# A change to a kernel

A Trainium2 kernel in Tile. Each change is traced through the code before it is run; then its result is given, and at the end why.

## The inputs

From the reference program:

~~~python
kernel_name = 'mk_gnn_resnorm_d1_gnn_r8_3e2c7a'
_drawn_inputs = setup_inputs
def setup_inputs(seed: int=0):
    np.random.seed(seed)
    _w = jnp.asarray
    def _rec_inputs():
        import jax
        import jax.numpy as jnp
        _gk = jax.random.key(seed)
        x = -0.000202 + 1 * jax.random.normal(jax.random.fold_in(_gk, 1), (12500, 128), jnp.float32)
        _s = jax.random.randint(jax.random.fold_in(_gk, 2), (200000,), 0, 12500, jnp.int32)
        _d = jax.random.randint(jax.random.fold_in(_gk, 3), (200000,), 0, 12500, jnp.int32)
        _loop = jnp.arange(12500, dtype=jnp.int32)
        src = jnp.concatenate([_s, _d, _loop])
        dst = jnp.concatenate([_d, _s, _loop])
        _o = jnp.argsort(dst, stable=True)
        src = src[_o]
        dst = dst[_o]
        return (x, src, dst)
    x, src, dst = _rec_inputs()
    def _L0_gnn_setup():
        import jax, jax.numpy as jnp
        import numpy as np
        N_NODES = 6250
        N_EDGES = 100000
        DIM = 128
        ATTN_DIM = 64
        key = jax.random.key(seed)
        ks = jax.random.split(key, 8)
        X = jax.random.normal(ks[0], (N_NODES, DIM), dtype=jnp.float32)
        edge_index = jax.random.randint(ks[1], (2, N_EDGES), 0, N_NODES, dtype=jnp.int64)
        s = 1.0 / np.sqrt(DIM)
        sa = 1.0 / np.sqrt(ATTN_DIM)
        Wq = jax.random.uniform(ks[2], (DIM, ATTN_DIM), jnp.float32, -s, s)
        Wk = jax.random.uniform(ks[3], (DIM, ATTN_DIM), jnp.float32, -s, s)
        Wphi = jax.random.uniform(ks[4], (ATTN_DIM,), jnp.float32, -sa, sa)
        Wy_w = jax.random.uniform(ks[5], (DIM, DIM), jnp.float32, -s, s)
        Wy_b = jax.random.uniform(ks[6], (DIM,), jnp.float32, -s, s)
        We = jax.random.uniform(ks[7], (ATTN_DIM, DIM), jnp.float32, -sa, sa)
        return {'X': X, 'edge_index': edge_index, 'Wq': Wq, 'Wk': Wk, 'Wphi': Wphi, 'Wy_w': Wy_w, 'Wy_b': Wy_b, 'We': We}
    _L0_gnn_all = _L0_gnn_setup()
    _L0_gnn_in = {k: v for k, v in _L0_gnn_all.items() if k in ('Wq', 'Wk', 'Wphi', 'Wy_w', 'Wy_b', 'We')}
    del _L0_gnn_all
    return {'x': x, 'src': src, 'dst': dst, 'L0_gnn_Wq': _L0_gnn_in['Wq'], 'L0_gnn_Wk': _L0_gnn_in['Wk'], 'L0_gnn_Wphi': _L0_gnn_in['Wphi'], 'L0_gnn_Wy_w': _L0_gnn_in['Wy_w'], 'L0_gnn_Wy_b': _L0_gnn_in['Wy_b'], 'L0_gnn_We': _L0_gnn_in['We']}
def setup_inputs(seed=0):
    import zlib
    import numpy as np
    out = dict(_drawn_inputs(seed))
    spreads = {}
    factors = {}
    for name, (base, spread) in spreads.items():
        noise = np.random.default_rng([zlib.crc32(name.encode()), seed]).standard_normal(out[name].shape)
        drawn = base * np.exp(spread * noise) if base else spread * noise
        out[name] = jnp.asarray(drawn.astype(out[name].dtype))
    for name, factor in factors.items():
        out[name] = (out[name] * factor).astype(out[name].dtype)
    return out
~~~

## The kernel

This version passes the check below. Parts that the changes do not touch are left out, as marked.

~~~python
from contextlib import ExitStack
import concourse.bass as bass
import concourse.tile as tile
from concourse import bass_isa, mybir
from concourse.masks import make_identity
from concourse._compat import with_exitstack
F32 = mybir.dt.float32
BF16 = mybir.dt.bfloat16
I32 = mybir.dt.int32
AF = mybir.ActivationFunctionType
ALU = mybir.AluOpType
AX = mybir.AxisListType
PSUM = bass.MemoryType.PSUM
DRAM = bass.MemoryType.DRAM
P = 128
EPS = 1e-5
G = 4
DEEP = 12
TAIL = 9
SOON = 8
COLS = 21
LOOPS = (77, 110)
NCB = 7
ENDS = (4, 2, 1)
FAR = 256.0
NONE = -1.0e30
BEYOND = 1 << 30
CH = 1024
PAD = float.fromhex("0x1.fffffep+0")
KEY0 = 1 << 29
SPLIT = (
    ((0, 128),),
    ((32, 64), (64, 128), (0, 32)),
    ((64, 128), (0, 64)),
    ((96, 128), (0, 96)),
)
N_ACC = 2
GROUP = 6
BODY = 48
CHUNK = 7
def gnn_resnorm(tc, x, src, dst, wq, wk, wphi, wy, wyb, we, out):
    nc = tc.nc
    with tc.tile_pool(name="flag", bufs=1) as fp:
        flag = fp.tile([1, 1], I32, name="flag")
        one_pass(tc, x, src, dst, wq, wk, wphi, wy, wyb, we, out, flag)
        bad = nc.values_load(flag, min_val=0, max_val=1)
        with tc.If(bad > 0):
            general(tc, x, src, dst, wq, wk, wphi, wy, wyb, we, out)
def symmetry(nc, pool, mps, ka, kb, tmp, src, dst, nodes, ident, iota, row, bad):
    E = src.shape[0]
    C = ka.shape[1]
    LC = C.bit_length() - 1
    LP = P.bit_length() - 1
    n = E // P
    rem = E - n * P
    W = n + 1 if rem else n
    assert C == 2**LC and P == 2**LP and W < C and nodes <= 1 << 14
    for t, s in ((ka, src), (kb, dst)):
        i = t.bitcast(I32)
        nc.sync.dma_start(out=i[:, :n], in_=s[0 : n * P].rearrange("(p f) -> p f", p=P))
        if rem:
            nc.vector.memset(i[:, n : n + 1], 0)
            nc.sync.dma_start(out=i[:rem, n : n + 1], in_=s[n * P : E].unsqueeze(1))
    yield
    for c in range(0, W, CH):
        m = min(CH, W - c)
        s, d = ka.bitcast(I32)[:, c : c + m], kb.bitcast(I32)[:, c : c + m]
        lo, hi, eq = tmp[0].bitcast(I32)[:, :m], tmp[1].bitcast(I32)[:, :m], tmp[2][:, :m]
        nc.vector.tensor_tensor(lo, s, d, ALU.min)
        yield
        nc.vector.tensor_tensor(hi, s, d, ALU.max)
        yield
        nc.vector.tensor_tensor(eq, s, d, ALU.is_equal)
        yield
        nc.vector.tensor_tensor(s, s, d, ALU.is_lt)
        yield
        nc.vector.tensor_scalar(lo, lo, 15, KEY0, op0=ALU.logical_shift_left, op1=ALU.bitwise_or)
        yield
        nc.vector.scalar_tensor_tensor(
            lo, hi, 1, lo, op0=ALU.logical_shift_left, op1=ALU.bitwise_or
        )
        yield
        nc.vector.tensor_tensor(lo, lo, s, ALU.bitwise_or)
        yield
        nc.vector.scalar_tensor_tensor(
            ka[:, c : c + m], eq, PAD, tmp[0][:, :m], op0=ALU.mult, op1=ALU.max
        )
        yield
    nc.vector.memset(ka[:, W:], PAD)
    rowi = pool.tile([P, 1], I32, name="rowi")
    nc.vector.tensor_copy(rowi, row)
    biti = pool.tile([P, LP], I32, name="biti")
    for b in range(LP):
        nc.vector.tensor_scalar(
            biti[:, b : b + 1], rowi, b, 1, op0=ALU.logical_shift_right, op1=ALU.bitwise_and
        )
    sgn = pool.tile([P, LP], F32, name="sgn")
    nc.vector.tensor_scalar(sgn, biti, -2.0, 1.0, op0=ALU.mult, op1=ALU.add)
    turn = pool.tile([P, LP + 1], F32, name="turn")
    nc.vector.tensor_copy(turn[:, 0:1], sgn[:, 0:1])
    nc.vector.tensor_copy(turn[:, LP : LP + 1], sgn[:, LP - 1 : LP])
    nc.vector.tensor_tensor(turn[:, 1:LP], sgn[:, 0 : LP - 1], sgn[:, 1:LP], ALU.mult)
    yield
    cur, nxt = ka, kb
    def up(d):
        nonlocal cur, nxt
        i = cur.rearrange("p (c s d) -> p c s d", s=2, d=d)
        o = nxt.rearrange("p (c s d) -> p c s d", s=2, d=d)
        for s, op in enumerate((ALU.min, ALU.max)):
            nc.vector.tensor_tensor(o[:, :, s, :], i[:, :, 0, :], i[:, :, 1, :], op)
            yield
        cur, nxt = nxt, cur
    def both_ways(d, k):
        nonlocal cur, nxt
        pat = "p (b w c s d) -> p b w c s d"
        i = cur.rearrange(pat, w=2, s=2, d=d, c=2**k // (2 * d))
        o = nxt.rearrange(pat, w=2, s=2, d=d, c=2**k // (2 * d))
        for w in range(2):
            for s in range(2):
                op = ALU.max if s != w else ALU.min
                nc.vector.tensor_tensor(
                    o[:, :, w, :, s, :], i[:, :, w, :, 0, :], i[:, :, w, :, 1, :], op
                )
            yield
        cur, nxt = nxt, cur
    def transposed():
        nonlocal cur, nxt
        for c in range(0, C, 4 * P):
            pt = mps.tile([P, 512], F32, name="mps")
            for j in range(4):
                nc.tensor.transpose(
                    pt[:, j * P : (j + 1) * P], cur[:, c + j * P : c + (j + 1) * P], ident
                )
            nc.scalar.copy(nxt[:, c : c + 4 * P], pt)
            yield
        cur, nxt = nxt, cur
    for k in range(1, LC):
        for j in reversed(range(k)):
            yield from both_ways(2**j, k)
    for k in range(LC, LC + LP + 1):
        for c in range(0, C, C // 2):
            v = cur[:, c : c + C // 2]
            nc.scalar.activation(v, v, AF.Copy, scale=turn[:, k - LC : k - LC + 1])
            yield
        if k > LC:
            yield from transposed()
            for j in reversed(range(k - LC)):
                yield from up(2**j)
            yield from transposed()
        for j in reversed(range(LC)):
            yield from up(2**j)
    ki = cur.bitcast(I32)
    nk = C // CH
    follow = pool.tile([P, 1], I32, name="follow")
    nc.sync.dma_start(out=follow[0 : P - 1, :], in_=ki[1:P, 0:1])
    nc.sync.dma_start(out=follow[P - 1 : P, :], in_=ki[P - 1 : P, C - 1 : C])
    one = pool.tile([P, 1], I32, name="one")
    nc.vector.memset(one, 1)
    ups = pool.tile([P, nk], F32, name="ups")
    for c in range(nk):
        t = tmp[0].bitcast(I32)
        nc.vector.tensor_tensor(
            t, ki[:, c * CH : (c + 1) * CH], one.to_broadcast([P, CH]), ALU.bitwise_and
        )
        yield
        nc.vector.tensor_reduce(ups[:, c : c + 1], t, AX.X, ALU.add)
        yield
    tot = pool.tile([P, 1], F32, name="tot")
    nc.vector.tensor_reduce(tot, ups, AX.X, ALU.add)
    nc.vector.tensor_scalar(tot, tot, 2.0, -float(C), op0=ALU.mult, op1=ALU.add)
    lower = pool.tile([P, P], F32, name="lower")
    nc.vector.tensor_scalar(lower, iota, row[:, 0:1], None, op0=ALU.is_gt)
    yield
    pt = mps.tile([P, 512], F32, name="mps")
    nc.tensor.matmul(pt[:, 0:1], lhsT=lower, rhs=tot, start=True, stop=True)
    run = pool.tile([P, nk + 1], F32, name="run")
    nc.vector.tensor_copy(run[:, 0:1], pt[:, 0:1])
    yield
    off = pool.tile([P, nk], F32, name="off")
    for c in range(nk):
        a = c * CH
        di, d1, s = tmp[0].bitcast(I32), tmp[1], tmp[2]
        nc.vector.tensor_tensor(
            di, ki[:, a : a + CH], one.to_broadcast([P, CH]), ALU.bitwise_and
        )
        yield
        nc.vector.tensor_tensor(d1, di, one.to_broadcast([P, CH]), ALU.subtract)
        yield
        nc.vector.tensor_tensor_scan(s, di, d1, run[:, c : c + 1], op0=ALU.add, op1=ALU.add)
        yield
        nc.vector.tensor_copy(run[:, c + 1 : c + 2], s[:, CH - 1 : CH])
        m = CH if c < nk - 1 else CH - 1
        nc.vector.tensor_tensor(
            di[:, :m], ki[:, a : a + m], ki[:, a + 1 : a + 1 + m], ALU.bitwise_xor
        )
        if m < CH:
            nc.vector.tensor_tensor(di[:, m:], ki[:, C - 1 : C], follow, ALU.bitwise_xor)
        yield
        nc.vector.scalar_tensor_tensor(d1, di, 1.5, s, op0=ALU.is_gt, op1=ALU.mult)
        yield
        nc.vector.tensor_reduce(
            off[:, c : c + 1], d1, AX.X, ALU.max, apply_absolute_value=True
        )
        yield
    nc.vector.tensor_reduce(bad, off, AX.X, ALU.max)
    yield
@with_exitstack
def one_pass(ctx, tc, x, src, dst, wq, wk, wphi, wy, wyb, we, out, flag):
    nc = tc.nc
    N, D = x.shape
    A = wq.shape[1]
    E = src.shape[0]
    R = D + A + 1
    PITCH = 256
    NB = -(-N // P)
    NFULL = N // P
    LAST = N - NFULL * P
    NCH = NB // NCB
# ... lines 219 to 224 left out
    SQ = COLS * P
    SHARE = SQ + LOOPS[0]
    FIRST = E - P * SHARE
    NA = -(-FIRST // P)
    rem = FIRST - (NA - 1) * P
    NBA = -(-NA // P)
    NT = NA + P * COLS
    assert NA % P > 1 and LOOPS[1] < P
    def window(first, m):
        y = ((first + m / 2) * N / E - P // 2) / 32 + 0.5
        assert min(y % 1, 1 - y % 1) > 2e-4 or m <= P
        return max(0, min((NB * P - P) // 32, int(y // 1)))
    FULL = P * E / (E - N)
    SHIFT = 0.5
# ... lines 239 to 249 left out
    NG = len(groups)
    const = ctx.enter_context(tc.tile_pool(name="const", bufs=1))
    idxp = ctx.enter_context(tc.tile_pool(name="idxp", bufs=2))
    xp = ctx.enter_context(tc.tile_pool(name="xp", bufs=3))
    nump = ctx.enter_context(tc.tile_pool(name="nump", bufs=2))
    wk1 = ctx.enter_context(tc.tile_pool(name="wk1", bufs=2))
    wk2 = ctx.enter_context(tc.tile_pool(name="wk2", bufs=3))
    qwp = ctx.enter_context(tc.tile_pool(name="qwp", bufs=8))
    qp = ctx.enter_context(tc.tile_pool(name="qp", bufs=8))
    accp = ctx.enter_context(tc.tile_pool(name="accp", bufs=8))
    bps = ctx.enter_context(tc.tile_pool(name="bps", bufs=1, space=PSUM))
    xps = ctx.enter_context(tc.tile_pool(name="xps", bufs=1, space=PSUM))
    qps = ctx.enter_context(tc.tile_pool(name="qps", bufs=1, space=PSUM))
    dps = ctx.enter_context(tc.tile_pool(name="dps", bufs=2, space=PSUM))
    aps = ctx.enter_context(tc.tile_pool(name="aps", bufs=2, space=PSUM))
    mps = ctx.enter_context(tc.tile_pool(name="mps", bufs=1, space=PSUM))
    ctx.enter_context(tc.manual_schedule())
    idx_rows = {}
    def load_idx(b):
# ... lines 269 to 271 left out
        rs = idxp.tile([P, P], I32, name="rs")
        rd = idxp.tile([P, P + 1], I32, name="rd")
        ra = rd[:, 0:P]
        if full < P:
            ra = idxp.tile([P, P], I32, name="ra")
# ... lines 277 to 290 left out
    ident = const.tile([P, P], F32, name="ident")
    make_identity(nc, ident)
    iota = const.tile([P, P], F32, name="iota")
    nc.gpsimd.iota(iota, pattern=[[1, P]], base=0, channel_multiplier=0,
                   allow_small_or_imprecise_dtypes=True)
    row = const.tile([P, 1], F32, name="row")
    nc.gpsimd.iota(row, pattern=[[0, 1]], base=0, channel_multiplier=1,
                   allow_small_or_imprecise_dtypes=True)
    isrc = const.tile([P, (NBA + COLS) * P], I32, name="isrc")
    rows = const.tile([P, (NBA + COLS) * P], BF16, name="rows")
    none = const.tile([P, NBA * P + NT - NA], BF16, name="none")
    NOA = NBA * P
    def place(t):
        if t < NA:
            return t, t % P, t // P, t
        p, c = divmod(t - NA, COLS)
        return NOA + c * P + p, p, NBA + c, NOA + t - NA
    def spread_src(b, f):
        pt = mps.tile([P, 512], F32, name="mps")
        nc.tensor.transpose(pt[:, 0:P], f, ident)
        nc.vector.tensor_copy(isrc[:, b * P : (b + 1) * P], pt[:, 0:P])
    def spread_row(b, r):
        pt = mps.tile([P, 512], F32, name="mps")
        nc.tensor.transpose(pt[:, 0:P], r, ident)
        if b < NBA:
            to = none[:, b * P : (b + 1) * P]
        else:
            to = none[:, NOA:].rearrange("p (t c) -> p t c", c=COLS)[:, :, b - NBA]
        nc.vector.tensor_scalar(to, pt[:, 0:P], 0.0, NONE, op0=ALU.is_equal, op1=ALU.mult)
        nc.scalar.copy(rows[:, b * P : (b + 1) * P], r)
    base = const.tile([P, NBA + COLS], F32, name="base")
    least = const.tile([P, NBA + COLS], F32, name="least")
    most = const.tile([P, NBA + COLS], F32, name="most")
    firsts = const.tile([P, NBA], F32, name="firsts")
    falls = const.tile([P, NBA + 1], F32, name="falls")
    def prep_idx(b):
        rs, rd, ra = idx_rows.pop(b)
        f = idxp.tile([P, P], F32, name="f")
# ... lines 329 to 331 left out
        eq = idxp.tile([P, P], F32, name="eq")
        nc.vector.tensor_tensor(eq, rs, rd[:, 0:P], ALU.is_equal)
        rise = idxp.tile([P, P], F32, name="rise")
# ... lines 335 to 339 left out
        da = idxp.tile([P, P], I32, name="da")
# ... lines 341 to 343 left out
        r = idxp.tile([P, P], F32, name="r")
# ... lines 345 to 352 left out
    def check_idx(b, ra):
        n = min(P, NA - b * P)
        brow = idxp.tile([1, P], F32, name="brow")
# ... lines 356 to 363 left out
        pt = mps.tile([P, 512], F32, name="mps")
# ... lines 365 to 367 left out
        if b == NBA - 1:
            f = idxp.tile([P, P], F32, name="f")
# ... lines 370 to 377 left out
    bufs = [const.tile([P, G, PITCH], F32, name=f"xe{i}") for i in range(DEEP)]
    def gather(g):
        t0, m = groups[g]
        xe = bufs[g % DEEP]
        for j in range(m):
            k = place(t0 + j)[0]
            nc.gpsimd.indirect_dma_start(
                out=xe[:, j, 0:D], out_offset=None, in_=x,
                in_offset=bass.IndirectOffsetOnAxis(ap=isrc[:, k : k + 1], axis=0),
            )
    for g in range(DEEP):
        gather(g)
    ka = const.tile([P, 4 * CH], F32, name="ka")
    kb = const.tile([P, 4 * CH], F32, name="kb")
    tmp = [const.tile([P, CH], F32, name=f"tmp{i}") for i in range(3)]
    wins = const.tile([P, 2 * A + D], F32, name="wins")
    nc.scalar.dma_start(out=wins[:, 0:A], in_=wk)
    nc.scalar.dma_start(out=wins[:, A : 2 * A], in_=wq)
    phi = const.tile([P, A + 1], F32, name="phi")
    nc.scalar.dma_start(out=phi[:, 0:A], in_=wphi.partition_broadcast(P))
    nc.scalar.dma_start(out=wins[:, 2 * A :], in_=wy)
    web = const.tile([A + 1, D], F32, name="web")
# ... lines 400 to 402 left out
    def load_x(c):
# ... lines 404 to 406 left out
        xs[c] = xp.tile([P, NCB, D], F32, name="xs")
# ... lines 408 to 419 left out
    identb = const.tile([P, P], BF16, name="identb")
    nc.vector.tensor_copy(identb, ident)
    other = const.tile([P, P], BF16, name="other")
    nc.vector.tensor_scalar(other, ident, FAR, -FAR, op0=ALU.mult, op1=ALU.add)
    row1 = const.tile([P, 1], F32, name="row1")
    nc.vector.tensor_scalar(row1, row, float(P), None, op0=ALU.add)
    eps = const.tile([P, 1], F32, name="eps")
    nc.vector.memset(eps, EPS)
    ones = const.tile([1, P], F32, name="ones")
# ... lines 429 to 436 left out
    wy_c = const.tile([P, D], F32, name="wy_c")
    web_c = const.tile([A + 1, D], F32, name="web_c")
    def centre():
        mean = const.tile([P, 2], F32, name="mean")
        nc.vector.tensor_reduce(mean[:, 0:1], wy_s, AX.X, ALU.add)
        nc.vector.tensor_reduce(mean[: A + 1, 1:2], web, AX.X, ALU.add)
        nc.vector.tensor_scalar_mul(mean[:, 0:1], mean[:, 0:1], 1.0 / D)
        nc.vector.tensor_scalar_mul(mean[: A + 1, 1:2], mean[: A + 1, 1:2], 1.0 / D)
        nc.vector.tensor_scalar(wy_c, wy_s, mean[:, 0:1], None, op0=ALU.subtract)
        nc.vector.tensor_scalar(web_c, web, mean[: A + 1, 1:2], None, op0=ALU.subtract)
        yield
    scores = const.tile([P, NT], F32, name="scores")
    loops = const.tile([P, NB], F32, name="loops")
    den = const.tile([P, NB], F32, name="den")
    dfl = const.tile([P, NB], F32, name="dfl")
    smax = const.tile([P, 1], F32, name="smax")
# ... lines 453 to 455 left out
    uneven = const.tile([P, 1], F32, name="uneven")
    count = const.tile([P, 1], F32, name="count")
    def squeeze():
# ... lines 459 to 470 left out
        y = wk2.tile([P, COLS], F32, name="y")
        y0 = wk2.tile([P, 1], F32, name="y0")
# ... lines 473 to 478 left out
        yi = wk2.tile([P, COLS], I32, name="yi")
        nc.vector.tensor_copy(yi, y)
        yf = wk2.tile([P, COLS], F32, name="yf")
# ... lines 482 to 493 left out
        fall = wk2.tile([P, -(-SHARE // CH)], F32, name="fall")
# ... lines 495 to 528 left out
        all31 = wk2.tile([P, 1], I32, name="all31")
# ... lines 530 to 549 left out
        for c in range(COLS):
            v = ai[:, c * P : (c + 1) * P]
            si = wk2.tile([P, P], I32, name="si")
            nc.vector.tensor_single_scalar(si, v, 15, op=ALU.logical_shift_right)
            f = wk2.tile([P, P], F32, name="sf")
            nc.vector.tensor_scalar(f, si, float(N - 1), None, op0=ALU.min)
            ri = wk2.tile([P, P], I32, name="ri")
# ... lines 557 to 559 left out
            r = wk2.tile([P, P], F32, name="rf")
# ... lines 561 to 569 left out
    def prep_q(b):
# ... lines 571 to 574 left out
        pt = mps.tile([P, 512], F32, name="mps")
        nc.tensor.transpose(pt[:, 0:P], xb, ident)
        xt = wk2.tile([P, P], F32, name="xt")
        nc.scalar.copy(xt, pt[:, 0:P])
        yield
        pq = mps.tile([P, 512], F32, name="mps")
# ... lines 581 to 583 left out
        q = wk2.tile([P, A], F32, name="q")
        nc.scalar.copy(q, pq[:, 0:A])
        e = wk2.tile([P, A + 1], F32, name="e")
# ... lines 587 to 589 left out
        ep = wk2.tile([P, A + 1], F32, name="epb")
# ... lines 591 to 593 left out
        qs[b] = qp.tile([P, 3, A], BF16, name="qs")
# ... lines 595 to 599 left out
        w = wk2.tile([P, 1], F32, name="w")
        nc.scalar.activation(w, loops[:, b : b + 1], AF.Exp)
        accs[b] = accp.tile([P, R], F32, name="acc")
        nc.scalar.activation(accs[b][:, 0:D], xb, AF.Copy, scale=w[:, 0:1])
        nc.scalar.activation(accs[b][:, D:R], e, AF.Copy, scale=w[:, 0:1])
        sx = wk2.tile([P, 1], F32, name="sx")
        scr = wk2.tile([P, D], F32, name="scr")
# ... lines 607 to 610 left out
    def prep_w(w):
        b, r = divmod(w, 4)
        qw = qwp.tile([P, 3, A], BF16, name="qw")
        nc.sync.dma_start(out=qw[32 * r : P], in_=qs[b][32 * r : P])
        if r:
            nc.sync.dma_start(out=qw[0 : 32 * r], in_=qs[b + 1][0 : 32 * r])
        qws[w] = qw
        qws.pop(w - 8, None)
    st = {}
    def stage1(g):
        ones_of(g)
        xs_of(g)
    def ones_of(g):
        t0, m = groups[g]
        bc = bps.tile([P, G, P], F32, name="bc")
        for j in range(m):
            _, p, b, _ = place(t0 + j)
            nc.tensor.matmul(bc[:, j, :], lhsT=identb[:, p : p + 1].to_broadcast([P, P]),
                             rhs=rows[:, b * P : (b + 1) * P], start=True, stop=True)
        selT = wk1.tile([P, G, P], BF16, name="selT")
        nc.vector.tensor_scalar(
            selT[:, :m, :], bc[:, :m, :], row1[:, 0:1], None, op0=ALU.is_equal
        )
        st["ones", g] = selT
    def xs_of(g):
        t0, m = groups[g]
        xe = bufs[g % DEEP]
        px = xps.tile([P, G, P], F32, name="px")
        for j in range(m):
            nc.tensor.transpose(px[:, j, :], xe[:, j, 0:D], ident)
        xT = wk1.tile([P, G, P], F32, name="xT")
        nc.scalar.copy(xT[:, :m, :], px[:, :m, :])
        st["x", g] = xT
    def stage2(g):
        t0, m = groups[g]
        xe = bufs[g % DEEP]
        selT, xT = st.pop(("ones", g)), st.pop(("x", g))
        qk = qps.tile([P, G, A], F32, name="qk")
        far = dps.tile([P, G, P], F32, name="far")
        for j in range(m):
            nc.tensor.matmul(qk[:, j, :], lhsT=xT[:, j, :], rhs=wk_s, start=True, stop=False)
            for i in range(3):
                nc.tensor.matmul(qk[:, j, :], lhsT=selT[:, j, :], rhs=qws[win[t0 + j]][:, i, :],
                                 start=False, stop=i == 2)
            nc.tensor.matmul(far[:, j, :], lhsT=selT[:, j, :], rhs=other, start=True, stop=True)
        nc.scalar.activation(xe[:, :m, D : D + A], qk[:, :m, :], AF.Tanh)
        st["far", g] = far
    scored = 0
    def stage3(g):
        scores_of(g)
        weights_of(g)
    def scores_of(g):
        nonlocal scored
        t0, m = groups[g]
        xe = bufs[g % DEEP]
        ep = wk1.tile([P, G, A + 1], F32, name="ep")
        for j in range(m):
            nc.vector.scalar_tensor_tensor(
                ep[:, j, :], xe[:, j, D:R], 1.0, phi, op0=ALU.mult, op1=ALU.mult,
                accum_out=scores[:, t0 + j : t0 + j + 1],
            )
        s, k = scores[:, t0 : t0 + m], place(t0)[3]
        for t1, k1 in ((t0, k),) if t0 >= NA or t0 + m <= NA else ((t0, k), (NA, NOA)):
            t2 = min(t0 + m, NA) if t1 < NA else t0 + m
            nc.vector.tensor_tensor(
                scores[:, t1:t2], scores[:, t1:t2], none[:, k1 : k1 + t2 - t1], ALU.add
            )
        scored = t0 + m
    def weights_of(g):
        t0, m = groups[g]
        far = st.pop(("far", g))
        sel = wk1.tile([P, G, P], F32, name="sel")
        for j in range(m):
            nc.scalar.activation(
                sel[:, j, :], far[:, j, :], AF.Exp, bias=scores[:, t0 + j : t0 + j + 1]
            )
        st["sel", g] = sel
    done = []
    cur = {}
    def stage4(g):
        t0, m = groups[g]
        xe = bufs[g % DEEP]
        sel = st.pop(("sel", g))
        for j in range(m):
            t = t0 + j
            w = win[t]
            first = t == 0 or win[t - 1] != w
            last = t == NT - 1 or win[t + 1] != w
            if first:
                cur["u"] = aps.tile([P, 512], F32, name="u")
            u = cur["u"]
            nc.tensor.matmul(u[:, 0:R], lhsT=sel[:, j, :], rhs=xe[:, j, 0:R],
                             start=first, stop=last)
            if last:
                b, r = divmod(w, 4)
                for p0, p1 in SPLIT[r]:
                    a = accs[b + (p1 <= 32 * r)]
                    nc.vector.tensor_tensor(a[p0:p1, :], u[p0:p1, 0:R], a[p0:p1, :], ALU.add)
                nxt = win[t + 1] // 4 if t < NT - 1 else NB
                for b in sorted(accs):
                    if b < nxt:
                        done.append((b, accs.pop(b)))
    nums = {}
    raw = []
    def finish(b, a):
        c, j = divmod(b, NCB)
        if not j:
            nums[c] = nump.tile([P, NCB, D], F32, name="num")
        pt = mps.tile([P, 512], F32, name="mps")
        nc.tensor.transpose(pt[:, 0:P], a[:, 0:D], ident)
        nc.tensor.transpose(pt[: A + 1, P : 2 * P], a[:, D:R], ident)
        ut = wk2.tile([P, P], F32, name="ut")
        et = wk2.tile([A + 1, P], F32, name="et")
        copy = nc.scalar.copy if b < NB - 1 else nc.vector.tensor_copy
        copy(ut, pt[:, 0:P])
        copy(et, pt[: A + 1, P : 2 * P])
        copy(den[:, b : b + 1], a[:, R - 1 : R])
        yield
        pn = mps.tile([P, 512], F32, name="mps")
        nc.tensor.matmul(pn[:, 0:D], lhsT=ut, rhs=wy_c, start=True, stop=False)
        nc.tensor.matmul(pn[:, 0:D], lhsT=et, rhs=web_c, start=False, stop=True)
        if b < NB - 1:
            nc.scalar.copy(nums[c][:, j, :], pn[:, 0:D])
        else:
            raw.append(pn[:, 0:D])
        if b + 1 in norms and b + 1 < NB - ENDS[-1]:
            rest.append(norm(norms[b + 1], b + 1))
    seen = seen_q = 0
    def floor_of(pt=None, pf=None):
        nonlocal seen, seen_q
        t1, b1 = scored, ready_q
        most_of = []
        if t1 > seen:
            most_of.append((P, scores[:, seen:t1]))
        if min(b1, NFULL) > seen_q:
            most_of.append((P, loops[:, seen_q : min(b1, NFULL)]))
        if b1 == NB > seen_q:
            most_of.append((LAST, loops[:LAST, NFULL:NB]))
        seen, seen_q = t1, b1
        for n, v in most_of:
            top = wk2.tile([P, 1], F32, name="top")
            nc.vector.tensor_reduce(top[:n], v, AX.X, ALU.max)
            nc.vector.tensor_tensor(smax[:n], smax[:n], top[:n], ALU.max)
        pt = pt or mps.tile([P, 512], F32, name="mps")
        nc.tensor.transpose(pt[:1, 0:P], smax, ident)
        m1 = wk2.tile([1, 1], F32, name="m1")
        nc.vector.tensor_reduce(m1, pt[:1, 0:P], AX.X, ALU.max)
        yield
        pf = pf or mps.tile([P, 512], F32, name="mps")
        nc.tensor.matmul(pf[:, 0:1], lhsT=ones, rhs=m1, start=True, stop=True)
        floor = wk2.tile([P, 1], F32, name="floor")
        nc.scalar.activation(floor, pf[:, 0:1], AF.Exp)
        nc.vector.tensor_scalar_mul(floor, floor, 1e-9)
        yield
        return floor
    def norm(b0, b1, floor=None, after=None):
        n = b1 - b0
        c, j = divmod(b0, NCB)
        num, xc = nums[c][:, j : j + n, :], xs[c][:, j : j + n, :]
        floor = floor or (yield from floor_of())
        nc.vector.tensor_scalar(dfl[:, b0:b1], den[:, b0:b1], floor[:, 0:1], None, op0=ALU.add)
        rden = wk1.tile([P, NCB], F32, name="rden")
        nc.vector.reciprocal(rden[:, :n], dfl[:, b0:b1])
        var = wk1.tile([P, NCB], F32, name="var")
        for j in range(n):
            nc.vector.scalar_tensor_tensor(
                num[:, j, :], raw[0] if raw and b1 == NB else num[:, j, :],
                rden[:, j : j + 1], xc[:, j, :],
                op0=ALU.mult, op1=ALU.add,
            )
            scr = wk2.tile([P, D], F32, name="scr")
            nc.scalar.activation(scr, num[:, j, :], AF.Square, accum_out=var[:, j : j + 1])
            if j % 2:
                yield
        rstd = wk1.tile([P, NCB], F32, name="rstd")
        nc.scalar.activation(rstd[:, :n], var[:, :n], AF.Sqrt, bias=eps[:, 0:1], scale=1.0 / D)
        yield
        nc.vector.reciprocal(rstd[:, :n], rstd[:, :n])
        for j in range(n):
            if after:
                nc.vector.tensor_scalar_mul(num[:, j, :], num[:, j, :], rstd[:, j : j + 1])
                after()
            else:
                nc.scalar.activation(
                    num[:, j, :], num[:, j, :], AF.Copy, scale=rstd[:, j : j + 1]
                )
            if j % 3 == 2:
                yield
        b2 = min(b1, NFULL)
        if b2 > b0:
            nc.sync.dma_start(
                out=out[b0 * P : b2 * P, :].rearrange("(c p) d -> p c d", p=P),
                in_=num[:, : b2 - b0, :],
            )
        if b1 > NFULL:
            nc.sync.dma_start(out=out[NFULL * P : N, :], in_=num[:LAST, NFULL - b0, :])
        if b1 == c * NCB + NCB:
            del xs[c], nums[c]
    bad = const.tile([P, 7], F32, name="bad")
    square = const.tile([P, P], F32, name="square")
    def checks():
        nc.vector.memset(square, 1.0)
        nc.vector.tensor_tensor(least, base, least, ALU.is_gt)
        nc.vector.tensor_reduce(bad[:, 1:2], least, AX.X, ALU.max)
        nc.vector.tensor_tensor(most, most, base, ALU.subtract)
        nc.vector.tensor_single_scalar(most, most, P - 0.5, op=ALU.is_gt)
        yield
        nc.vector.tensor_reduce(bad[:, 2:3], most, AX.X, ALU.max)
        c = wk2.tile([P, 3], F32, name="c")
        nc.vector.tensor_scalar(c[:, 0:1], count, -float(LOOPS[0]), None, op0=ALU.add)
        nc.vector.tensor_scalar(c[:, 1:2], count, -float(LOOPS[1]), None, op0=ALU.add)
        nc.vector.tensor_tensor(bad[:, 3:4], c[:, 0:1], c[:, 1:2], ALU.mult)
        nc.vector.tensor_copy(bad[:, 4:5], uneven)
        nc.vector.tensor_reduce(c[:, 2:3], firsts, AX.X, ALU.add)
        nc.vector.tensor_tensor(c[:, 2:3], c[:, 2:3], count, ALU.add)
        yield
        pt = mps.tile([P, 512], F32, name="mps")
        nc.tensor.matmul(pt[:, 0:1], lhsT=square, rhs=c[:, 2:3], start=True, stop=True)
        nc.vector.tensor_single_scalar(bad[:, 5:6], pt[:, 0:1], float(N), op=ALU.not_equal)
        nc.vector.tensor_reduce(c[:, 2:3], falls, AX.X, ALU.min)
        nc.vector.tensor_scalar_mul(bad[:, 6:7], c[:, 2:3], -1.0)
        yield
    prep = []
    ends = []
    rest = []
    next_q = next_w = ready_q = 0
    def step(*queues):
        for tasks in queues:
            while tasks:
                try:
                    next(tasks[0])
                    return True
                except StopIteration:
                    tasks.pop(0)
        return False
    def block(b):
        nonlocal ready_q
        yield from prep_q(b)
        ready_q = b + 1
    def windows(w):
        prep_w(w)
        yield from ()
    def ask(g):
        nonlocal next_q, next_w
        wl = win[sum(groups[min(g, NG - 1)]) - 1]
        while next_w <= wl:
            while next_q < min(NB, next_w // 4 + 2):
                prep.append(block(next_q))
                next_q += 1
            prep.append(windows(next_w))
            next_w += 1
    later = [squeeze(),
             symmetry(nc, const, mps, ka, kb, tmp, src, dst, N, ident, iota, row, uneven),
             checks()]
    prep.append(first)
    ask(1)
    while step(prep):
        pass
    prep += [prep_idx(b) for b in range(1, NBA)] + [centre()]
    ask(SOON)
    def more():
        for b in done:
            ends.append(finish(*b))
        done.clear()
    at_sort = None
    for g in range(NG - TAIL):
        if g >= 2:
            stage3(g - 2)
        stage1(g)
        if g >= 3:
            stage4(g - 3)
        if g >= 1:
            stage2(g - 1)
        h = g - 3 + DEEP
        if DEEP <= h < NG:
            while sum(groups[h]) > NA and not squeezed:
                step(later)
            gather(h)
        ask(g + SOON)
        while win[sum(groups[g + 1]) - 1] not in qws:
            step(prep)
        more()
        step(prep, ends, rest)
        if not squeezed:
            step(later)
            if g % 3 == 0:
                step(later)
        else:
            at_sort = at_sort or g
            if (g - at_sort) * 8 // 9 != (g - at_sort - 1) * 8 // 9:
                step(later)
        if g % 4 == 0:
            step(prep, ends, rest)
    while step(ends, rest, later):
        pass
    g = NG - TAIL
    stage3(g - 2)
    stage4(g - 3)
    stage2(g - 1)
    scores_of(g - 1)
    ones_of(g)
    for h in range(g - 3 + DEEP, NG):
        gather(h)
    for g in range(NG - TAIL, NG):
        ask(g)
        while win[sum(groups[g]) - 1] not in qws:
            step(prep)
        xs_of(g)
        weights_of(g - 1)
        stage4(g - 2)
        more()
        stage2(g)
        if g + 1 < NG:
            ones_of(g + 1)
        scores_of(g)
        step(ends)
        step(ends)
    last_floor = []
    worst = const.tile([1, 1], F32, name="worst")
    def verdict():
        nc.vector.tensor_scalar(den, den, last_floor[0][:, 0:1], None, op0=ALU.add)
        nc.vector.tensor_tensor(den, den, dfl, ALU.not_equal)
        nc.vector.tensor_reduce(bad[:, 0:1], den, AX.X, ALU.max)
        badm = wk2.tile([P, 1], F32, name="badm")
        nc.vector.tensor_reduce(badm, bad, AX.X, ALU.max)
        pt = mps.tile([P, 512], F32, name="mps")
        nc.tensor.transpose(pt[:1, 0:P], badm, ident)
        nc.vector.tensor_reduce(worst, pt[:1, 0:P], AX.X, ALU.max)
        nc.vector.tensor_single_scalar(flag, worst, 0.0, op=ALU.is_gt)
    pt, pf = (p.tile([P, G, P], F32, name=n)[:, 0, :] for p, n in ((xps, "px"), (bps, "bc")))
    def at_last():
        last_floor.append((yield from floor_of(pt, pf)))
        nc.scalar.activation(wk2.tile([P, 1], F32, name="top"), eps, AF.Sqrt)
    floors = at_last()
    stage4(NG - 2)
    weights_of(NG - 1)
    next(floors)
    stage4(NG - 1)
    more()
    for _ in floors:
        pass
    b1 = NB - ENDS[-1]
    early = norm(b1 - ENDS[-2], b1, last_floor[0])
    step(ends)
    next(early)
    while step(ends):
        pass
    next(early)
    late = norm(b1, NB, last_floor[0], verdict)
    next(late)
    for norms_left in (early, late):
        for _ in norms_left:
            pass
@with_exitstack
def general(ctx, tc, x, src, dst, wq, wk, wphi, wy, wyb, we, out):
    nc = tc.nc
    N, D = x.shape
    A = wq.shape[1]
    E = src.shape[0]
    R = D + 1 + A
    NB = -(-N // P)
    NFULL = N // P
    LAST = N - NFULL * P
    NPAD = NB * P
    NROWS = NPAD + P
    NCHUNK = NB // CHUNK
    assert NB % CHUNK == 0 and NFULL == NB - 1
    const = ctx.enter_context(tc.tile_pool(name="const", bufs=1))
    dram = ctx.enter_context(tc.tile_pool(name="dram", bufs=1, space=DRAM))
    kv_tab = dram.tile([NPAD, R], F32, name="kv_tab")
    q_tab = dram.tile([NPAD, A], F32, name="q_tab")
    accs = [dram.tile([NROWS, R], F32, name=f"acc{i}") for i in range(N_ACC)]
    xs = const.tile([P, NB, D], F32, name="xs")
    nc.vector.memset(xs[:, NFULL, :], 0.0)
    for c in range(NCHUNK):
        b0, b1 = c * CHUNK, min((c + 1) * CHUNK, NFULL)
        nc.sync.dma_start(
            out=xs[:, b0:b1, :], in_=x[b0 * P : b1 * P, :].rearrange("(c p) d -> p c d", p=P)
        )
    nc.sync.dma_start(out=xs[:LAST, NFULL, :], in_=x[NFULL * P : N, :])
    wall = const.tile([P, D + 2 * A], F32, name="wall")
    nc.scalar.dma_start(out=wall[:, 0:D], in_=wy)
    nc.scalar.dma_start(out=wall[:, D : D + A], in_=wk)
    nc.scalar.dma_start(out=wall[:, D + A : D + 2 * A], in_=wq)
    bias = const.tile([P, D], F32, name="bias")
    nc.scalar.dma_start(out=bias, in_=wyb.partition_broadcast(P))
    phi = const.tile([P, A], F32, name="phi")
    nc.scalar.dma_start(out=phi, in_=wphi.partition_broadcast(P))
    we_sb = const.tile([A, D], F32, name="we_sb")
    nc.scalar.dma_start(out=we_sb, in_=we)
    ident = const.tile([P, P], F32, name="ident")
    make_identity(nc, ident)
    before = const.tile([P, P], F32, name="before")
    nc.gpsimd.memset(before, 1.0)
    nc.gpsimd.affine_select(
        out=before, in_=before, compare_op=ALU.is_gt, fill=0.0, base=0,
        pattern=[[-1, P]], channel_multiplier=1,
    )
    spare = const.tile([P, 1], F32, name="spare")
    nc.gpsimd.iota(
        spare, pattern=[[0, 1]], base=NPAD, channel_multiplier=1,
        allow_small_or_imprecise_dtypes=True,
    )
    eps = const.tile([P, 1], F32, name="eps")
    nc.vector.memset(eps, EPS)
    nshift = const.tile([P, 1], F32, name="nshift")
    nc.vector.tensor_reduce(nshift, phi, AX.X, ALU.add, apply_absolute_value=True)
    nc.vector.tensor_scalar(nshift, nshift, -64.0, 0.0, op0=ALU.add, op1=ALU.max)
    nc.vector.tensor_scalar_mul(nshift, nshift, -1.0)
    smax = const.tile([P, 1], F32, name="smax")
    nc.vector.memset(smax, -3.0e38)
    per = NROWS * R // P
    part = per // 9
    assert per * P == NROWS * R and part * 9 == per
    with tc.tile_pool(name="zero", bufs=1) as zp:
        zero = zp.tile([P, part], F32, name="zero")
        nc.gpsimd.memset(zero, 0.0)
        for acc in accs:
            flat = acc.rearrange("n r -> (n r)").rearrange("(p f) -> p f", p=P)
            for i in range(9):
                nc.scalar.dma_start(out=flat[:, i * part : (i + 1) * part], in_=zero)
        with tc.tile_pool(name="prj", bufs=2) as pp, tc.tile_pool(
            name="prj_t", bufs=3
        ) as tp, tc.tile_pool(name="prj_ps", bufs=3, space=PSUM) as ps:
            for c in range(NCHUNK):
                kvs = pp.tile([P, CHUNK, R], F32, name="kvs")
                qs = pp.tile([P, CHUNK, A], F32, name="qs")
                nc.gpsimd.memset(kvs[:, :, D : D + 1], 1.0)
                for j in range(CHUNK):
                    pt = ps.tile([P, P], F32, name="pt")
                    nc.tensor.transpose(pt, xs[:, c * CHUNK + j, :], ident)
                    xt = tp.tile([P, P], F32, name="xt")
                    nc.vector.tensor_copy(xt, pt)
                    po = ps.tile([P, D + 2 * A], F32, name="po")
                    nc.tensor.matmul(po, lhsT=xt, rhs=wall, start=True, stop=True)
                    nc.vector.tensor_tensor(kvs[:, j, 0:D], po[:, 0:D], bias, ALU.add)
                    nc.scalar.copy(kvs[:, j, D + 1 : R], po[:, D : D + A])
                    nc.scalar.copy(qs[:, j, :], po[:, D + A : D + 2 * A])
                rows = slice(c * CHUNK * P, (c + 1) * CHUNK * P)
                nc.sync.dma_start(
                    out=kv_tab[rows, :].rearrange("(c p) r -> p c r", p=P), in_=kvs
                )
                nc.sync.dma_start(
                    out=q_tab[rows, :].rearrange("(c p) a -> p c a", p=P), in_=qs
                )
    with tc.tile_pool(name="idx", bufs=2) as ip, tc.tile_pool(
        name="rows", bufs=4
    ) as rp, tc.tile_pool(name="wrk", bufs=3) as wp, tc.tile_pool(
        name="sel_ps", bufs=3, space=PSUM
    ) as sps, tc.tile_pool(name="sum_ps", bufs=3, space=PSUM) as ups:
        def edges(first, nt, n):
            ld = "(p t) -> p t"
            isrc = ip.tile([P, BODY], I32, name="isrc")
            idst = ip.tile([P, BODY], I32, name="idst")
            nc.sync.dma_start(
                out=isrc[:n, :nt], in_=src[bass.ds(first, n * nt)].rearrange(ld, p=n)
            )
            nc.sync.dma_start(
                out=idst[:n, :nt], in_=dst[bass.ds(first, n * nt)].rearrange(ld, p=n)
            )
            fsrc = ip.tile([P, BODY], F32, name="fsrc")
            nc.vector.tensor_copy(fsrc[:n, :nt], isrc[:n, :nt])
            scores = ip.tile([P, BODY], F32, name="scores")
            groups = [(g, min(GROUP, nt - g)) for g in range(0, nt, GROUP)]
            def gather(g, m):
                kv = rp.tile([P, GROUP, R], F32, name="kv")
                q = rp.tile([P, GROUP, A], F32, name="q")
                for j in range(m):
                    t = g + j
                    nc.gpsimd.indirect_dma_start(
                        out=kv[:n, j, :], out_offset=None, in_=kv_tab,
                        in_offset=bass.IndirectOffsetOnAxis(ap=idst[:n, t : t + 1], axis=0),
                    )
                    nc.gpsimd.indirect_dma_start(
                        out=q[:n, j, :], out_offset=None, in_=q_tab,
                        in_offset=bass.IndirectOffsetOnAxis(ap=isrc[:n, t : t + 1], axis=0),
                    )
                return kv, q
            def compute(g, m, kv, q):
                sels = []
                for j0 in range(0, m, 2):
                    srow = sps.tile([P, 2, P], F32, name="srow")
                    for j in range(j0, min(j0 + 2, m)):
                        nc.tensor.transpose(
                            srow[:n, j - j0, :n],
                            fsrc[:n, g + j : g + j + 1].to_broadcast([n, n]),
                            ident[:n, :n],
                        )
                    sels.append(srow)
                seen = wp.tile([P, GROUP], F32, name="seen")
                for j in range(m):
                    scr = wp.tile([P, P], F32, name="scr")
                    nc.vector.scalar_tensor_tensor(
                        scr[:n, :n], sels[j // 2][:n, j % 2, :n], fsrc[:n, g + j : g + j + 1],
                        before[:n, :n], op0=ALU.is_equal, op1=ALU.mult,
                        accum_out=seen[:n, j : j + 1],
                    )
                off = wp.tile([P, GROUP], F32, name="off")
                nc.vector.tensor_scalar(
                    off[:n, :m], fsrc[:n, g : g + m], spare[:n, 0:1], -1.0,
                    op0=ALU.subtract, op1=ALU.mult,
                )
                mov = wp.tile([P, GROUP], F32, name="mov")
                nc.vector.scalar_tensor_tensor(
                    mov[:n, :m], seen[:n, :m], 0.5, off[:n, :m], op0=ALU.is_gt, op1=ALU.mult
                )
                to = wp.tile([P, GROUP], I32, name="to")
                nc.vector.tensor_tensor(to[:n, :m], mov[:n, :m], fsrc[:n, g : g + m], ALU.add)
                e = kv[:n, :m, D + 1 : R]
                nc.vector.tensor_tensor(e, e, q[:n, :m, :], ALU.add)
                nc.scalar.activation(e, e, AF.Tanh)
                we_ = wp.tile([P, GROUP, A], F32, name="we_")
                nc.vector.tensor_tensor(
                    we_[:n, :m, :], e, phi[:n].unsqueeze(1).to_broadcast([n, m, A]), ALU.mult
                )
                nc.vector.tensor_reduce(scores[:n, g : g + m], we_[:n, :m, :], AX.X, ALU.add)
                w = wp.tile([P, GROUP], F32, name="w")
                nc.scalar.activation(
                    w[:n, :m], scores[:n, g : g + m], AF.Exp, bias=nshift[:n, 0:1]
                )
                for j0 in range(0, m, 2):
                    k = min(2, m - j0)
                    pu = ups.tile([P, 2, R], F32, name="pu")
                    for j in range(j0, j0 + k):
                        sel = wp.tile([P, P], F32, name="sel")
                        nc.vector.tensor_scalar(
                            sel[:n, :n], sels[j // 2][:n, j % 2, :n],
                            fsrc[:n, g + j : g + j + 1], w[:n, j : j + 1],
# ... lines 1139 to 1144 left out
                    su = wp.tile([P, 2, R], F32, name="su", bufs=6)
                    nc.scalar.copy(su[:n, :k, :], pu[:n, :k, :])
                    for j in range(j0, j0 + k):
# ... lines 1148 to 1153 left out
                        )
            ahead = [gather(*groups[0])]
            for i, (g, m) in enumerate(groups):
                if i + 1 < len(groups):
                    ahead.append(gather(*groups[i + 1]))
                compute(g, m, *ahead.pop(0))
            most = wp.tile([P, 1], F32, name="most")
# ... lines 1161 to 1172 left out
    floor = const.tile([P, 1], F32, name="floor")
# ... lines 1174 to 1176 left out
    with tc.tile_pool(name="fin", bufs=2) as fp, tc.tile_pool(
        name="fin_t", bufs=3
    ) as tp, tc.tile_pool(name="fin_ps", bufs=3, space=PSUM) as ps:
        for c in range(NCHUNK):
            rows = slice(c * CHUNK * P, (c + 1) * CHUNK * P)
            parts = []
            for a, acc in enumerate(accs):
                s = fp.tile([P, CHUNK, R], F32, name=f"s{a}")
# ... lines 1185 to 1191 left out
            rden = fp.tile([P, CHUNK], F32, name="rden")
            nc.vector.tensor_scalar(rden, s[:, :, D], floor[:, 0:1], None, op0=ALU.add)
            nc.vector.reciprocal(rden, rden)
            y = fp.tile([P, CHUNK, D], F32, name="y")
            mv = fp.tile([P, CHUNK, 2], F32, name="mv")
            for j in range(CHUNK):
                pt = ps.tile([A, P], F32, name="pt")
                nc.tensor.transpose(pt, s[:, j, D + 1 : R], ident)
                et = tp.tile([A, P], F32, name="et")
                nc.scalar.copy(et, pt)
                po = ps.tile([P, D], F32, name="po")
# ... lines 1203 to 1208 left out
                st = tp.tile([P, 6], F32, name="st")
                nc.vector.bn_stats(st, y[:, j, :])
                nc.vector.bn_aggr(mv[:, j, :], st)
            rstd = fp.tile([P, CHUNK], F32, name="rstd")
# ... lines 1213 to 1226 left out
_INS = ['x', 'src', 'dst', 'L0_gnn_Wq', 'L0_gnn_Wk', 'L0_gnn_Wphi', 'L0_gnn_Wy_w', 'L0_gnn_Wy_b', 'L0_gnn_We']
_OUTS = [((12500, 128), 'float32')]
def kernel(**inputs):
# ... lines 1230 to 1236 left out
    for name in _INS:
        a = _np.ascontiguousarray(inputs[name])
        arrays[f"in_{name}_dram"] = a
        args.append(nc.dram_tensor(f"in_{name}_dram", a.shape, _mybir.dt.from_np(a.dtype), kind="ExternalInput").ap())
    for i, (shape, dtype) in enumerate(_OUTS):
        dt = _mybir.dt.from_np(_np.dtype(dtype))
        args.append(nc.dram_tensor(f"out_{i}_dram", shape, dt, kind="ExternalOutput").ap())
    with _tile.TileContext(nc) as tc:
        gnn_resnorm(tc, *args)
    r = _run(nc, [arrays], core_ids=[0])
    got = tuple(r.results[0][f"out_{i}_dram"] for i in range(len(_OUTS)))
    return got[0]
~~~

## The check

Each version is built for the chip and then run in the instruction-level simulator with its race detector on. The run must end, and the outputs must be finite and agree with the reference within bounds. A version can fail by a data race, a semaphore race, a deadlock, NaN or inf, wrong values, a read of memory that it has not written, or a refusal by the build. The simulator fills memory that was never written with NaN and refuses most reads of bytes that still belong to an earlier tile. Tile gives a tile its slot at its first write; tiles of one tag take their slots in the order in which the code first writes them, while other ready work may be reordered; a deadlock over slots is found when the kernel is built.

## Change 1, to the kernel above

~~~diff
--- before.py
+++ after.py
@@ -16,7 +16,7 @@
 EPS = 1e-5
 G = 4
 DEEP = 12
-TAIL = 9
+TAIL = 11
 SOON = 8
 COLS = 21
 LOOPS = (77, 110)
@@ -901,16 +901,18 @@
                 step(later)
         if g % 4 == 0:
             step(prep, ends, rest)
+    print("left", len(later), len(rest), len(ends), len(prep))
+    n = 0
     while step(ends, rest, later):
-        pass
+        n += 1
+    print(n)
     g = NG - TAIL
     stage3(g - 2)
     stage4(g - 3)
     stage2(g - 1)
     scores_of(g - 1)
     ones_of(g)
-    for h in range(g - 3 + DEEP, NG):
-        gather(h)
+    gather(g - 3 + DEEP)
     for g in range(NG - TAIL, NG):
         ask(g)
         while win[sum(groups[g]) - 1] not in qws:
@@ -919,12 +921,15 @@
         weights_of(g - 1)
         stage4(g - 2)
         more()
+        if g - 2 + DEEP < NG:
+            gather(g - 2 + DEEP)
         stage2(g)
         if g + 1 < NG:
             ones_of(g + 1)
         scores_of(g)
-        step(ends)
-        step(ends)
+        if g < NG - 3:
+            step(prep, ends)
+            step(prep, ends)
     last_floor = []
     worst = const.tile([1, 1], F32, name="worst")
     def verdict():
@@ -945,6 +950,7 @@
     stage4(NG - 2)
     weights_of(NG - 1)
     next(floors)
+    step(ends)
     stage4(NG - 1)
     more()
     for _ in floors:
~~~

### Trace

1. The diff, hunk by hunk.
- Hunk 1: `TAIL` 9 to 11. The main loop ends two groups earlier, and the tail loop runs 11 trips.
- Hunk 2: two `print` calls and a counter `n` around the drain loop, at trace time only.
- Hunk 2, end: the gather loop before the tail becomes one `gather(g - 3 + DEEP)`, writing `bufs[.. % 12][:, j, 0:D]` and reading `isrc`.
- Hunk 3a: `gather(g - 2 + DEEP)` inside the tail, after `stage4(g - 2)` and `more()`.
- Hunk 3b: `step(ends)` twice becomes `step(prep, ends)` twice, only for `g < NG - 3`. This touches tags `mps` (one slot), `acc` (8), `qs` (8), `qw` (8), `num` (2), `xs` (3).
- Hunk 4: one `step(ends)` between `next(floors)` and `stage4(NG - 1)`.

2. Sizes. E = 412500, N = 12500, NB = 98, LAST = 84. SQ = 2688, SHARE = 2765, FIRST = 412500 − 353920 = 58580, NA = 458, NT = 458 + 2688 = 3146. With G = 4 this gives roughly 790 groups. One 128-node block spans about 3146/98 = 32 tiles, or 8 groups, and a 32-node window step spans about 2 groups. The construction of `groups`, `win` and `norms` is left out; group sizes near the end cannot be read off.

3. Is every group gathered exactly once? Write g0 = NG − 11. The last main trip is g = NG − 12, with `h = g - 3 + DEEP` = NG − 3, so the main loop gathers up to NG − 3. The single call is `gather(g0 + 9)` = NG − 2, in range. In the tail, g = NG − 11 gives `g - 2 + DEEP` = NG − 1, gathered. g = NG − 10 gives NG, refused by `< NG`. Coverage is complete with no repeat. With TAIL = 9 the old loop `range(NG, NG)` was empty, which agrees with the main loop then reaching NG − 1.

4. Do the two new gathers overwrite a buffer still to be read? `gather(NG - 2)` writes the buffer of group NG − 14 = g0 − 3. Its last reader is the matmul `rhs=xe[:, j, 0:R]` in `stage4(g - 3)`, traced three lines above the gather. `gather(NG - 1)` writes the buffer of NG − 13 = g0 − 2, and `stage4(g - 2)` for g = g0 is traced just before it. Both follow the pattern of the main loop, where `gather(h)` follows `stage4(g - 3)`. Tile records the write-after-read dependency on the named tile `xe{i}` and emits the wait between the matmul and the indirect DMA. The readers `xs_of(NG - 2)` and `xs_of(NG - 1)` come nine and ten trips later, under a read-after-write dependency.

5. Do the index columns exist? The gathers read `isrc[:, k : k + 1]` of squeezed tiles. `while step(ends, rest, later)` has run `later` to its end, `squeeze()` included, before both calls. Columns D:R are untouched by a gather: `stage2` writes D:D+A before `scores_of` reads them, and the last column is handled as before.

6. Are windows ready? The last main `ask(g + SOON)` now reaches NG − 4, where it used to reach NG − 2. The tail's `ask(g)` would add any window still missing for NG − 3 … NG − 1, and `while win[...] not in qws: step(prep)` forces the windows before `stage2(g)`. `ask` queues `block(next_q)` up to `next_w // 4 + 2` ahead of `windows(next_w)`, so `qs[b + 1]` and `accs[b + 1]` exist before `prep_w` and `stage4` use them.

7. Does `step(prep, ends)` run prep too far ahead? At the tail's start `prep` holds requests up to group NG − 4, about seven groups, roughly four windows, past the group in use. `qws.pop(w - 8)` and the 8 `qw` slots allow 8. `stage2(g)` is traced before the steps, so the window of g has been read already. Live `acc` tiles number about four: the current block, two ahead and one waiting in `ends`. That stays under 8, and no slot cycle forms there.

8. Is the single `mps` slot interleaved between tasks? In `prep_q` and `finish`, the first `pt` is written and copied out (`nc.scalar.copy(xt, pt[:, 0:P])`, `copy(ut, ...)`) before the `yield`. `pn` is copied into `nums[c]` in the same step for b < NB − 1. Only `raw.append(pn[:, 0:D])` for b = 97 holds the slot, and block 97 enters `done` only at t = NT − 1, after the new `step(ends)`. The rest of `prep_q` is left out, but `prep` and `ends` already alternate in the main loop. The last floor uses `pt, pf` from `xps` and `bps`, so the added `step(ends)` does not take a slot from it.

9. Is `ends` drained far enough for `early`? `early = norm(94, 96... )` needs checking: b1 = 98 − ENDS[-1] = 97 and `b1 - ENDS[-2]` = 95, so `early = norm(95, 97)`. Its first `next` reads `den[:, 95:97]` and `nums[13][:, 4:6, :]`, so `finish(96)` must be fully traced by then. A `finish` takes one returning step for its first half; the next `step` runs its second half and carries on into the following task's first half. Between the tail and `next(early)` there are now two steps: the new one and the `step(ends)` after `more()`.

10. When does block 96 finish? The last window is clamped to (98·128 − 128)/32 = 388, block 97. Window 388 starts when the tile centre passes about node 12464, leaving roughly 36 nodes, about 9 tiles. Block 96 is done in the `stage4` holding the last tile of window 387, about tile NT − 10. With groups of 4 that is group NG − 3 or so, handled in tail trip g = NG − 1 and moved by `more()`. Then the new `step(ends)` runs the first half of `finish(96)`. The step after `more()` runs its second half and the first half of `finish(97)`, and `next(early)` sees both writes. Smaller end groups only move block 96 earlier. Block 95 is done about 8 groups before, near NG − 11, with steps still active until NG − 4, though `prep` takes them first; 16 steps cover a few prep tasks and one finish. Had block 96 completed only in `stage4(NG - 2)`, it would reach `ends` after the new step and fail in the old code as well, which passes.

11. Tail norms. Finishing block 94 may append `norm(…, 95)` to `rest` if 95 is in `norms`. Block 94 is done near NG − 19, inside the main loop, which ends at NG − 12 with `stage4(NG - 15)`. The drain loop runs it. With two fewer groups the margin is about four groups, so `dfl` is written before `verdict` reads it. `rest` is never stepped after the drain, so this margin matters and rests on unseen group sizes.

12. `floor_of` in earlier norms sees fewer scores. Where a stale floor leaves `dfl` different from `den` plus the last floor, `verdict` sets `flag` and `general` recomputes, which affects time only. `ready_q` reaches 98 before the last floor because window 388 was forced.

13. Weighing. The gathers are complete and ordered after their buffers' last readers. The riskiest access is `next(early)` reading `nums[13]` for block 96, closed by the added `step(ends)` after `next(floors)`. The second is a norm left in `rest`, closed by the drain loop if step 11's margin holds. The forecast is a pass, with an unwritten read as the residual risk.

Verdict before the run: it passes the check (chance of passing: 77 in 100).

### Result

The version passed the check.

## Why change 1 passed

A near version read memory that it had not written, or went out of bounds:

~~~text
RuntimeError: Attempt to read data for sbuf tensor num_56759 (id: 4798) accessed memory that's potentially conflicting with
  - num_48322 (line 718, id: 4098)
~~~

From that version to this one:

~~~diff
--- before.py
+++ after.py
@@ -951,4 +951,5 @@
     weights_of(NG - 1)
     next(floors)
+    step(ends)
     stage4(NG - 1)
     more()
~~~

The tightest place is `next(early)`, where `norm(95, 97)` reads `den[:, 95:97]` and `nums[13][:, 4:6, :]`, so `finish(96)` must be fully traced first. The rule comes from the code: one `step(ends)` stops at the `yield` in `finish`, and only the next step traces `nc.scalar.copy(nums[c][:, j, :], pn[:, 0:D])`.

In the kernel before the change, the tail's two unconditional `step(ends)` likely completed block 96. The guard `if g < NG - 3` removes them from the last three trips. One step then remains before `next(early)`, and it runs only the first half of `finish(96)`.

The near version stops there: `nums[13][:, 5, :]` is read before it is written. With `nump` at `bufs=2`, those bytes still belong to an earlier `num` tile, which fits the message pairing `num_56759` with `num_48322`. The message does not name the block, but one `step(ends)` ends at most one `finish`, so a failure with one step and a pass with two leave only block 96. Past that read, the stale bytes would enter `var` and `rstd`, and the late copy of `pn` would overwrite the row that `norm` had written, so block 96's rows would be stored wrong (not run).

The added `step(ends)` after `next(floors)` runs the first half. The step after `more()` then writes `num` before `early` reads it. `finish(97)` cannot be taken by the new step, because it enters `ends` only at the later `more()`. The two new gathers each follow the `stage4` that last reads their buffer.

On a chip. No chip run of this version is shown, and a pass in the simulator leaves that open.

The trace in hindsight. The forecast was right. Steps 9 and 10 decided it, and the near version confirms the read they named. Step 9's slip "norm(94, 96... )" is corrected in place to `norm(95, 97)`. Step 10's "16 steps" matches eight trips of two steps, from NG − 11 to NG − 4, but by its own estimate block 95 reaches `ends` only in trip NG − 9, which leaves 12 of them for its `finish`. Step 4 miscounts: `stage4(g - 3)` stands four lines above the gather, not three, and the order it relies on holds.

Steps 2, 7, 10 and 11 rested on the left-out `groups`, `win` and `norms`. Step 5 rested on an unprinted write of column R − 1, and step 8 on the rest of `prep_q`. The pass settles slot pressure and unwritten reads in the simulator. The near version's failure shows that a `finish` was still pending at the end, and the pass with one more step fixes it as block 96's. The pass does not show whether `flag` sent the run through `general`.

To carry over. When a change removes or guards `step(...)` calls that drive generator tasks, count the steps left before each fixed-position consumer, and check that the writes after each task's `yield` are traced before the first read of that tile.
